# A change to a kernel

A Trainium2 kernel in raw Bass. Each change is traced through the code before it is run; then its result is given, and at the end why.

## The inputs

From the reference program:

~~~python
kernel_name = 'mk_perceiver_d1_seqx_r4_ab7ae9'
~~~

The reference program's inputs, by name, type and shape:

~~~text
x: float32 [1, 128, 256]
ctx_1024: float32 [1, 12544, 256]
L0_xattn_W: float32 [256, 256]
L0_xattn_b: float32 [256]
L0_attn_proj_w: float32 [256, 768]
L0_attn_proj_b: float32 [768]
L0_attn_filter_time: float32 [2, 1, 512, 256]
L0_ffn_norm_g: float32 [256]
L0_ffn_norm_b: float32 [256]
L0_ffn_slot_g: float32 [256]
L0_ffn_slot_b: float32 [256]
L0_ffn_scale: float32 [1]
L0_ffn_slot_embeds: float32 [16, 64, 256]
L0_ffn_Wg: float32 [16, 256, 512]
L0_ffn_bg: float32 [16, 512]
L0_ffn_Wu: float32 [16, 256, 512]
L0_ffn_bu: float32 [16, 512]
L0_ffn_Wd: float32 [16, 512, 256]
L0_ffn_bd: float32 [16, 256]
~~~

## The kernel

This version passes the check below. Parts that the changes do not touch are left out, as marked.

~~~python
import concourse.bass as bass
from concourse import mybir
from contextlib import ExitStack
def perceiver_kernel(nc, x, ctx_in, xattn_W, proj_w, proj_b, filter_time, norm_g, norm_b,
                     scale, slot_embeds, Wg, Wu, Wd, biases, columns, tables, out):
    fp32 = mybir.dt.float32
    fp32r = mybir.dt.float32r
    ALU = mybir.AluOpType
    ACT = mybir.ActivationFunctionType
    AX = mybir.AxisListType
    P = 128
    D = x.shape[2]
    DK = D // P
    KEYS = ctx_in.shape[1]
    TILES = KEYS // P
    GT = 4
    GROUPS = -(-TILES // GT)
    LAST = GROUPS - 1
    LAST_T = TILES - LAST * GT
    RING = 4
    LOOPS = (GROUPS - 5) // RING
    FIRST = 3
    ORDER = filter_time.shape[0]
    E, SL = slot_embeds.shape[0], slot_embeds.shape[1]
    F = Wg.shape[2]
    FC = F // P
    PAIRS = E * SL // P
    SLOTS = E * SL
    WSLOTS = 6
    EARLY = 2
    BSLOTS = 3
    PIECES = ((0, 1), (1, 4), (4, 8))
    FEED = 2 * EARLY
    EPS = 1e-5
    BIG = 3.0e38
    def tiles_of(g):
        return LAST_T if g == LAST else GT
    st = ExitStack()
    with st:
        def sem(name):
            return st.enter_context(nc.semaphore(name))
        def sb(name, shape, dt=fp32, where=st):
            return where.enter_context(nc.sbuf_tensor(name, shape, dt))
        bank = [st.enter_context(nc.psum_tensor(f"bank{i}", [P, 512], fp32)) for i in range(8)]
        tab = sb("tab", [P, 5, P])
        ident, dft_c, dft_s, inv_c, inv_s = (tab[:, i, :] for i in range(5))
        x_sb = sb("x_sb", [P, D])
        x1 = sb("x1", [P, D])
# ... lines 49 to 66 left out
        O = sb("O", [P, D + 2])
# ... lines 68 to 86 left out
        att = ExitStack()
        raw = sb("raw", [P, RING, GT, D], fp32, att)
        cT_hi = sb("cT_hi", [P, 2, DK, GT * P], fp32r, att)
        cT_lo = sb("cT_lo", [P, 2, DK, GT * P], fp32r, att)
        q_hi = sb("q_hi", [P, DK, P], fp32r, att)
        q_lo = sb("q_lo", [P, DK, P], fp32r, att)
        pre = ExitStack()
        W_sb = sb("W_sb", [P, DK, D], fp32, pre)
        WW = sb("WW", [P, DK, D], fp32, pre)
# ... lines 96 to 100 left out
        prob = sb("prob", [P, 2, GT * P], fp32, att)
        pT_hi = sb("pT_hi", [P, 2, GT * P], fp32r, att)
        pT_lo = sb("pT_lo", [P, 2, GT * P], fp32r, att)
        c_hi = sb("c_hi", [P, RING, GT, D + 2], fp32r, att)
        c_lo = sb("c_lo", [P, RING, GT, D], fp32r, att)
# ... lines 106 to 131 left out
        ld_pw = sem("ld_pw")
        ld_raw = [sem(f"ld_raw{i}") for i in range(RING)]
        ld_early = sem("ld_early")
        ld_wgu = [sem(f"ld_wgu{i}") for i in range(WSLOTS)]
# ... lines 136 to 144 left out
        ball_rdy, Wb_ps, Wb_rdy = sem("ball_rdy"), sem("Wb_ps"), sem("Wb_rdy")
        q_ps, qhi_rdy, q_rdy, s0_rdy = sem("q_ps"), sem("qhi_rdy"), sem("q_rdy"), sem("s0_rdy")
        stat_rdy = sem("stat_rdy")
        se_rdy, seT_ps, seT_rdy = sem("se_rdy"), sem("seT_ps"), sem("seT_rdy")
        gs_rdy = sem("gs_rdy")
        spec_ps, spec_rdy = sem("spec_ps"), sem("spec_rdy")
        cT_ps, cThi_rdy, cTlo_rdy = sem("cT_ps"), sem("cThi_rdy"), sem("cTlo_rdy")
        score_ps, negm_rdy = sem("score_ps"), sem("negm_rdy")
        prob_rdy, alpha_rdy = sem("prob_rdy"), sem("alpha_rdy")
        pT_ps, pThi_rdy, pTlo_rdy = sem("pT_ps"), sem("pThi_rdy"), sem("pTlo_rdy")
        chi_rdy, chi2_rdy, clo_rdy = sem("chi_rdy"), sem("chi2_rdy"), sem("clo_rdy")
        pv_ps, O_upd, one_set, l_rdy = (sem("pv_ps"), sem("O_upd"), sem("one_set"),
                                         sem("l_rdy"))
        proj_ps, v_rdy, freq_ps = sem("proj_ps"), sem("v_rdy"), sem("freq_ps")
# ... lines 159 to 170 left out
        ctx_v = ctx_in[0, :, :].rearrange("(p j) d -> p j d", p=P)
        def times(loop, static):
            return static if loop is None else loop * RING + static
        def twice(loop, static):
            return static if loop is None else loop * (2 * RING) + static
        def raw_count(loop, g):
            n = 16 * (g // RING + 1)
            return n if loop is None else loop * 16 + n
        def load_bias(eng, p):
            s = p % BSLOTS
            for a in range(2):
                eng.dma_start(bias[a * SL:(a + 1) * SL, s, :],
                              biases[2 * p + a:2 * p + a + 1, :].broadcast_to([SL, 2 * F + D])
                              ).then_inc(ld_bias[s], 16)
        def w_gu(slot, which, lo, hi):
            if slot < EARLY:
                return early_gu[:, which, 2 * slot + lo:2 * slot + hi, :, :]
            return late_gu[slot - EARLY][:, which, lo:hi, :, :]
        def w_d(slot, lo, hi):
            if slot < EARLY:
                return early_d[:, 2 * slot + lo:2 * slot + hi, :, :]
            return late_d[slot - EARLY][:, lo:hi, :, :]
        def load_hidden(eng, p):
            for i, w in enumerate((Wg, Wu)):
                eng.dma_start(w_gu(p % WSLOTS, i, 0, 2).rearrange("p e k f -> p (e k) f"),
                              w[2 * p:2 * p + 2, :, :].rearrange("e (k p) f -> p (e k) f", p=P)
                              ).then_inc(ld_wgu[p % WSLOTS], 16)
        def load_down(eng, p):
            eng.dma_start(w_d(p % WSLOTS, 0, 2).rearrange("p e c o -> p (e c) o"),
                          Wd[2 * p:2 * p + 2, :, :].rearrange("e (c p) o -> p (e c) o", p=P)
                          ).then_inc(ld_wd[p % WSLOTS], 16)
        XH_BANK = (4, 1)
        Q_BANK = (3, 4)
        def transpose_xh(pe, n):
            pe.wait_ge(xh_rdy, n + 1)
            for k in range(DK):
                last = nc.tensor.transpose(bank[XH_BANK[n]][:, k * P:(k + 1) * P], xh[:, k * P:(k + 1) * P], ident)
            last.then_inc(xhT_ps, 1)
        block = st.enter_context(nc.Block())
        @block.sync
        def _(sp):
            sp.dma_start(x_sb[:, :], x[0, :, :]).then_inc(ld_x, 16)
            sp.dma_start(W_sb[:, :, :], xattn_W.rearrange("(k p) d -> p k d", p=P)).then_inc(ld_W, 16)
            def load_rows(g):
                sp.dma_start(raw[:, g % RING, 0:tiles_of(g), :], ctx_v[:, g * GT:g * GT + tiles_of(g), :]
                             ).then_inc(ld_raw[g % RING], 16)
            load_rows(0)
            sp.wait_ge(ld_W, 16)
# ... lines 219 to 225 left out
            with sp.Fori(0, FEED) as n:
                for u in range(RING):
                    sp.wait_ge(score_ps, n * RING + (u + 1))
                    sp.wait_ge(clo_rdy, n * RING + (u + 1))
                    sp.dma_start(raw[:, u, :, :], ctx_v[:, bass.ds(n * (RING * GT) + (RING + u) * GT, GT), :]
                                 ).then_inc(ld_raw[u], 16)
                    if u < 2:
                        sp.dma_start(early_gu[:, u, bass.ds(n, 1), :, :].rearrange("p e k f -> p (e k) f"),
                                     (Wg, Wu)[u][bass.ds(n, 1), :, :].rearrange("e (k p) f -> p (e k) f", p=P)
                                     ).then_inc(ld_early, 16)
                    elif u == 2:
                        sp.dma_start(early_d[:, bass.ds(n, 1), :, :].rearrange("p e c o -> p (e c) o"),
                                     Wd[bass.ds(n, 1), :, :].rearrange("e (c p) o -> p (e c) o", p=P)
                                     ).then_inc(ld_early, 16)
            for g in range(RING * (FEED + 1), GROUPS):
                sp.wait_ge(score_ps, g - RING + 1)
                sp.wait_ge(clo_rdy, g - RING + 1)
                load_rows(g)
                if g == RING * (FEED + 1):
# ... lines 245 to 251 left out
            for p in range(BSLOTS):
                load_bias(sp, p)
            sp.wait_ge(clo_rdy, GROUPS)
            sp.wait_ge(score_ps, GROUPS)
            load_hidden(sp, EARLY)
            load_hidden(sp, EARLY + 1)
            sp.wait_ge(pv_ps, GROUPS)
            load_down(sp, EARLY)
            load_down(sp, EARLY + 1)
# ... lines 261 to 267 left out
            def reload_hidden(p):
                sp.wait_ge(up_ps, p - WSLOTS + 1)
                load_hidden(sp, p)
            def reload_down(p):
                sp.wait_ge(down_ps, p - WSLOTS + 1)
                load_down(sp, p)
            def reload_bias(p):
                sp.wait_ge(eout_rdy, p - BSLOTS + 1)
                load_bias(sp, p)
            for p in range(WSLOTS, PAIRS):
                reload_hidden(p)
                reload_down(p)
                reload_bias(p - WSLOTS + BSLOTS)
            for p in range(PAIRS - WSLOTS + BSLOTS, PAIRS):
                reload_bias(p)
            sp.wait_ge(res_rdy, 1)
            sp.dma_start(out[0, :, :], x1[:, :]).then_inc(st_out, 16)
            sp.wait_ge(st_out, 16)
        LT_BANK = (6, 7, 0)
        DISP_BANK = (2, 3, 1)
        SLOTS_AT = (((1, 0), (1, P)), ((4, 0), (5, 0)), ((5, 0), (1, 0)))
        UP_BANK = (2, 0)
        SE_BANK = (6, 3, 2, 6)
        @block.tensor
        def _(pe):
            def keep_busy(n):
                for _ in range(n):
                    nc.tensor.transpose(bank[0][:, 0:P], ident, ident)
            pe.wait_ge(idle_set, 1)
            for _ in range(3):
                nc.tensor.matmul(bank[7][:, 0:D], O[:, 0:P], O[:, 0:D], start=True, stop=True)
            def square_W(d):
                for e in range(DK):
                    last = nc.tensor.matmul(bank[6 + d][:, 0:D], W_sb[:, e, d * P:(d + 1) * P], W_sb[:, e, :],
                                            start=(e == 0), stop=(e == DK - 1))
                last.then_inc(WW_ps, 1)
            pe.wait_ge(ld_W, 16)
            square_W(0)
            pe.wait_ge(ld_ident, 16)
            transpose_xh(pe, 0)
            square_W(1)
            pe.wait_ge(ld_col, 16)
            for d in range(DK):
                for e in range(DK):
                    last = nc.tensor.matmul(bank[5][:, d:d + 1], W_sb[:, e, d * P:(d + 1) * P], col[:, 0, e:e + 1],
                                            start=(e == 0), stop=(e == DK - 1))
            last.then_inc(Wb_ps, 1)
            def spectrum(o):
                pe.wait_ge(ld_filt, 16)
                pe.wait_ge(ld_tab, 16)
                nc.tensor.matmul(bank[4 + o][:, 0:D], dft_s, filt[:, o, :], start=True, stop=True)
                nc.tensor.matmul(bank[4 + o][:, D:2 * D], dft_c, filt[:, o, :], start=True, stop=True
                                 ).then_inc(spec_ps, 1)
            def transpose_ctx(loop, g, slot, chunks=range(DK)):
                pe.wait_ge(ld_raw[slot], raw_count(loop, g))
                for h in chunks:
                    if loop is not None or g >= 1:
                        pe.wait_ge(cTlo_rdy, twice(loop, 2 * (g - 1) + h + 1))
                    for t in range(tiles_of(g) if loop is None else GT):
                        last = nc.tensor.transpose(bank[h][:, t * P:(t + 1) * P],
                                                   raw[:, slot, t, h * P:(h + 1) * P], ident)
                    last.then_inc(cT_ps, 1)
            def scores(loop, g, n):
                pe.wait_ge(cTlo_rdy, twice(loop, 2 * g + 2))
                if g == 0:
                    pe.wait_ge(q_rdy, DK)
                if g >= 2:
                    pe.wait_ge(negm_rdy, times(loop, g - 1))
                r = g % 2
                for h in range(DK):
                    nc.tensor.matmul(bank[2 + r][:, 0:n], q_hi[:, h, :], cT_hi[:, r, h, 0:n],
                                     start=(h == 0), stop=False)
                    nc.tensor.matmul(bank[2 + r][:, 0:n], q_hi[:, h, :], cT_lo[:, r, h, 0:n],
                                     start=False, stop=False)
                    last = nc.tensor.matmul(bank[2 + r][:, 0:n], q_lo[:, h, :], cT_hi[:, r, h, 0:n],
                                            start=False, stop=(h == DK - 1))
                last.then_inc(score_ps, 1)
            def transpose_prob(loop, g, nt):
                pe.wait_ge(prob_rdy, times(loop, g + 1))
                if g >= 2:
                    pe.wait_ge(pTlo_rdy, times(loop, g - 1))
                for t in range(nt):
                    last = nc.tensor.transpose(bank[4 + g % 2][:, t * P:(t + 1) * P],
                                               prob[:, g % 2, t * P:(t + 1) * P], ident)
                last.then_inc(pT_ps, 1)
            def weigh(loop, g, slot, nt):
                pe.wait_ge(pTlo_rdy, times(loop, g + 1))
                pe.wait_ge(clo_rdy, times(loop, g + 1))
                if g == 0:
                    pe.wait_ge(one_set, 1)
                if loop is not None or g >= 2:
                    pe.wait_ge(O_upd, times(loop, g - 1))
                r = g % 2
                for t in range(nt):
                    ph, pl = pT_hi[:, r, t * P:(t + 1) * P], pT_lo[:, r, t * P:(t + 1) * P]
                    nc.tensor.matmul(bank[6 + r][:, 0:D + 2], ph, c_hi[:, slot, t, :],
                                     start=(t == 0), stop=False)
                    nc.tensor.matmul(bank[6 + r][:, 0:D], ph, c_lo[:, slot, t, :],
                                     start=False, stop=False)
                    last = nc.tensor.matmul(bank[6 + r][:, 0:D + 2], pl, c_hi[:, slot, t, :],
                                            start=False, stop=(t == nt - 1))
                last.then_inc(pv_ps, 1)
            def step(loop, i):
                if i + 1 < GROUPS:
                    transpose_ctx(loop, i + 1, (i + 1) % RING)
                if i < GROUPS:
                    scores(loop, i, GT * P if loop is not None else tiles_of(i) * P)
                if 1 <= i <= GROUPS:
                    transpose_prob(loop, i - 1, GT if loop is not None else tiles_of(i - 1))
                if i >= 2:
                    weigh(loop, i - 2, (i - 2) % RING, GT if loop is not None else tiles_of(i - 2))
            transpose_ctx(None, 0, 0)
            pe.wait_ge(WW_rdy, DK)
            pe.wait_ge(xhT_rdy, 1)
            for d in range(DK):
                for k in range(DK):
                    nc.tensor.matmul(bank[Q_BANK[d]][:, 0:P], WW[:, k, d * P:(d + 1) * P],
                                     xhT[:, k, :], start=(k == 0), stop=(k == DK - 1))
            pe.wait_ge(Wb_rdy, 1)
            pe.wait_ge(ball_rdy, DK)
            for k in range(DK):
                nc.tensor.matmul(bank[3][:, P:P + 1], xhT[:, k, :], Wb[:, k:k + 1],
                                 start=(k == 0), stop=False)
            for k in range(DK):
                last = nc.tensor.matmul(bank[3][:, P:P + 1], b_all[:, k, :], col[:, 0, k:k + 1],
                                        start=False, stop=(k == DK - 1))
            last.then_inc(q_ps, 1)
            for i in range(FIRST):
                step(None, i)
            with pe.Fori(0, LOOPS) as n:
                for u in range(RING):
                    step(n, FIRST + u)
            for i in range(FIRST + RING * LOOPS, GROUPS + 2):
                step(None, i)
            pe.wait_ge(pTlo_rdy, GROUPS)
            for o in range(ORDER):
                spectrum(o)
            keep_busy(2)
            transpose_xh(pe, 1)
            keep_busy(4)
            pe.wait_ge(xhT_rdy, 2)
            pe.wait_ge(ld_pw, 32)
            def project(lo, hi, b):
                for k in range(DK):
                    last = nc.tensor.matmul(bank[b][:, 0:hi - lo], xhT[:, k, :], pw[:, k, lo:hi],
                                            start=(k == 0), stop=(k == DK - 1))
                last.then_inc(proj_ps, 1)
            def transpose_slots(n):
                k, half = n // 2, n % 2
                pe.wait_ge(se_rdy, 2 + half)
                if n == 3:
                    pe.wait_ge(seT_rdy, 1)
                for j in range(4):
                    last = nc.tensor.transpose(bank[SE_BANK[n]][:, j * P:(j + 1) * P],
                                               se[:, 4 * half + j, k * P:(k + 1) * P], ident)
                last.then_inc(seT_ps, 1)
            project(0, D, 2)
            project(D, 2 * D, 3)
            pe.wait_ge(spec_rdy, 2 * ORDER)
            for o in range(ORDER):
# ... lines 428 to 435 left out
                if o == 0:
                    project(2 * D, 3 * D, 7)
                else:
                    for n in range(4):
                        transpose_slots(n)
                    keep_busy(6)
            pe.wait_ge(z_rdy, 1)
            for k in range(DK):
                last = nc.tensor.transpose(bank[(7, 1)[k]][:, k * P:(k + 1) * P], xh[:, k * P:(k + 1) * P], ident)
            last.then_inc(zT_ps, 1)
            keep_busy(4)
            pe.wait_ge(xnT_rdy, DK)
            pe.wait_ge(seT_rdy, 4)
            def logits(n):
                lo, hi = PIECES[n]
                for k in range(DK):
                    last = nc.tensor.matmul(bank[3 + n][:, 0:(hi - lo) * P], xnT[:, k, :],
                                            seT[:, k, lo * P:hi * P], start=(k == 0), stop=(k == DK - 1))
                last.then_inc(L_ps, 1)
            def transpose_logits(n):
                lo, hi = PIECES[n]
                pe.wait_ge(L_rdy, n + 1)
                for c in range(lo, hi):
                    last = nc.tensor.transpose(bank[LT_BANK[n]][:, (c - lo) * P:(c - lo + 1) * P],
                                               comb[:, c * P:(c + 1) * P], ident)
                last.then_inc(LT_ps, 1)
            def transpose_dispatch(n):
                lo, hi = PIECES[n]
                pe.wait_ge(dT_rdy, n + 1)
                for c in range(lo, hi):
                    last = nc.tensor.transpose(bank[DISP_BANK[n]][:, (c - lo) * P:(c - lo + 1) * P],
                                               dT[:, c, :], ident)
                last.then_inc(disp_ps, 1)
            def gather(n):
                lo, hi = PIECES[n]
                pe.wait_ge(disp_rdy, n + 1)
                pe.wait_ge(xn_rdy, 1)
                for k in range(DK):
                    b, at = SLOTS_AT[n][k]
                    nc.tensor.matmul(bank[b][:, at:at + (hi - lo) * P], xn[:, k * P:(k + 1) * P],
                                     disp[:, lo * P:hi * P], start=True, stop=True).then_inc(slots_ps, 1)
            def combine_transpose(half):
                pe.wait_ge(cexp_rdy, half + 1)
                if half == 1:
                    pe.wait_ge(combT_rdy, 1)
                for j in range(4):
                    c = 4 * half + j
                    last = nc.tensor.transpose(bank[5][:, j * P:(j + 1) * P], comb[:, c * P:(c + 1) * P], ident)
                last.then_inc(combT_ps, 1)
            logits(0)
# ... lines 486 to 493 left out
            def hidden_of(p, which, b, done):
                s = p % WSLOTS
                if p < EARLY:
                    pe.wait_ge(ld_early, 16 * 3 * FEED)
                else:
                    pe.wait_ge(ld_wgu[s], 32)
                for k in range(DK):
                    for a in range(2):
                        last = nc.tensor.matmul(bank[b][a * SL:(a + 1) * SL, :],
                                                slotsT[:, k, p * P + a * SL:p * P + (a + 1) * SL],
                                                w_gu(s, which, a, a + 1)[:, 0, k, :], start=(k == 0), stop=(k == DK - 1))
                last.then_inc(done, 1)
# ... lines 506 to 518 left out
            def hidden_transpose(p):
                pe.wait_ge(hid_rdy, p + 1)
                if p >= 1:
                    pe.wait_ge(hidT_rdy, p)
                for c in range(FC):
                    last = nc.tensor.transpose(bank[3][:, c * P:(c + 1) * P], hid[:, c * P:(c + 1) * P], ident)
                last.then_inc(hidT_ps, 1)
            def mix_of(p):
                pe.wait_ge(eout_rdy, p + 1)
                if p == 0:
                    pe.wait_ge(combT_rdy, 2)
                last = nc.tensor.matmul(bank[1][:, 0:D], combT[:, p, :], eout[:, p % 2, :],
                                        start=(p == 0), stop=(p == PAIRS - 1))
                last.then_inc(mix_ps, 1)
# ... lines 533 to 564 left out
        def _(act):
            act.dma_start(ident, tables[:, 0, :]).then_inc(ld_ident, 16)
            act.dma_start(col[:, :, :], columns).then_inc(ld_col, 16)
            act.dma_start(scale_b[:, :], scale.rearrange("(a n) -> a n", a=1).broadcast_to([P, 1])
# ... lines 569 to 576 left out
            for h in range(DK):
                act.wait_ge(cT_ps, h + 1)
                nc.scalar.activation(cT_hi[:, 0, h, :], bank[h][:, :], ACT.Copy).then_inc(cThi_rdy, 1)
            act.wait_ge(q_ps, 1)
            for k in range(DK):
                nc.scalar.activation(q_hi[:, k, :], bank[Q_BANK[k]][:, 0:P], ACT.Identity,
                                     bias=nWb[:, k:k + 1]).then_inc(qhi_rdy, 1)
            def spectrum(o):
                act.wait_ge(spec_ps, o + 1)
                nc.scalar.activation(spec[:, o, 0:2, :].rearrange("p a d -> p (a d)"), bank[4 + o][:, :], ACT.Copy
                                     ).then_inc(spec_rdy, 1)
                nc.scalar.activation(spec[:, o, 2, :], bank[4 + o][:, 0:D], ACT.Copy, scale=-1.0
                                     ).then_inc(spec_rdy, 1)
            def ctx_hi(loop, g, n):
                for h in range(DK):
                    act.wait_ge(cT_ps, twice(loop, 2 * g + h + 1))
                    if g >= 2:
                        act.wait_ge(score_ps, times(loop, g - 1))
                    nc.scalar.activation(cT_hi[:, g % 2, h, 0:n], bank[h][:, 0:n], ACT.Copy
                                         ).then_inc(cThi_rdy, 1)
            def rows_hi(loop, g, slot, nt):
                act.wait_ge(ld_raw[slot], raw_count(loop, g))
                if loop is not None or g >= RING:
                    act.wait_ge(pv_ps, times(loop, g - RING + 1))
                nc.scalar.activation(c_hi[:, slot, nt // 2:nt, 0:D], raw[:, slot, nt // 2:nt, :], ACT.Copy
                                     ).then_inc(chi2_rdy, 1)
            def prob_hi(loop, g, n):
                act.wait_ge(pT_ps, times(loop, g + 1))
                if g >= 2:
                    act.wait_ge(pv_ps, times(loop, g - 1))
                nc.scalar.activation(pT_hi[:, g % 2, 0:n], bank[4 + g % 2][:, 0:n], ACT.Copy
                                     ).then_inc(pThi_rdy, 1)
            def exps(loop, g, n):
                act.wait_ge(negm_rdy, times(loop, g + 1))
                if g >= 2:
                    act.wait_ge(pT_ps, times(loop, g - 1))
                nc.scalar.activation(prob[:, g % 2, 0:n], nsc[:, g % 2, 0:n], ACT.Exp, scale=-1.0,
                                     bias=negm[:, g % RING:g % RING + 1]).then_inc(prob_rdy, 1)
                nc.scalar.activation(alpha[:, g % RING:g % RING + 1],
                                     negm[:, (g - 1) % RING:(g - 1) % RING + 1], ACT.Exp, scale=-1.0,
                                     bias=negm[:, g % RING:g % RING + 1]).then_inc(alpha_rdy, 1)
            def step(loop, i):
                full = loop is not None
                if i + 1 < GROUPS:
                    ctx_hi(loop, i + 1, (GT if full else tiles_of(i + 1)) * P)
                    rows_hi(loop, i + 1, (i + 1) % RING, GT if full else tiles_of(i + 1))
                if 1 <= i <= GROUPS:
                    prob_hi(loop, i - 1, (GT if full else tiles_of(i - 1)) * P)
                if i < GROUPS:
                    exps(loop, i, (GT if full else tiles_of(i)) * P)
            rows_hi(None, 0, 0, GT)
            ctx_hi(None, 1, GT * P)
            rows_hi(None, 1, 1, GT)
            ctx_hi(None, 2, GT * P)
            exps(None, 0, GT * P)
            rows_hi(None, 2, 2, GT)
            prob_hi(None, 0, GT * P)
            exps(None, 1, GT * P)
            for i in range(2, FIRST):
                step(None, i)
            with act.Fori(0, LOOPS) as n:
                for u in range(RING):
                    step(n, FIRST + u)
            for i in range(FIRST + RING * LOOPS, GROUPS + 1):
                step(None, i)
            for o in range(ORDER):
                spectrum(o)
            act.wait_ge(gs_rdy, 1)
            for n in range(4):
                act.wait_ge(seT_ps, n + 1)
                k, half = n // 2, n % 2
                nc.scalar.activation(seT[:, k, half * 512:(half + 1) * 512], bank[SE_BANK[n]][:, :],
                                     ACT.Identity, scale=col[:, 1, k:k + 1], bias=col[:, 2, k:k + 1]
                                     ).then_inc(seT_rdy, 1)
            act.wait_ge(zT_ps, 1)
            k = 1
            nc.scalar.activation(xnT[:, k, :], bank[1][:, k * P:(k + 1) * P], ACT.Identity,
                                 scale=col[:, 3, k:k + 1], bias=col[:, 4, k:k + 1]).then_inc(xnT_rdy, 1)
            def copy_logits(n):
                lo, hi = PIECES[n]
                act.wait_ge(L_ps, n + 1)
                act.wait_ge(L_rdy, n)
                nc.scalar.activation(comb[:, lo * P:hi * P], bank[3 + n][:, 0:(hi - lo) * P], ACT.Copy
                                     ).then_inc(L_rdy, 1)
            def exp_dispatch(n):
                lo, hi = PIECES[n]
                act.wait_ge(cmax_rdy, n + 1)
                for c in range(lo, hi):
                    last = nc.scalar.activation(dT[:, c, :], bank[LT_BANK[n]][:, (c - lo) * P:(c - lo + 1) * P],
                                                ACT.Exp, bias=cmax[:, c:c + 1], accum_out=csum[:, c:c + 1])
                last.then_inc(dexp_rdy, 1)
            def copy_slots(n):
                lo, hi = PIECES[n]
                b, at = SLOTS_AT[n][1]
                act.wait_ge(slots_ps, 2 * n + 2)
                nc.scalar.activation(slotsT[:, 1, lo * P:hi * P], bank[b][:, at:at + (hi - lo) * P], ACT.Copy
                                     ).then_inc(slots_rdy, 1)
# ... lines 674 to 678 left out
            def combine_copy(half):
                act.wait_ge(combT_ps, half + 1)
                act.wait_ge(disp_ps, 3)
                nc.scalar.activation(combT[:, 4 * half:4 * half + 4, :].rearrange("p j n -> p (j n)"),
                                     bank[5][:, :], ACT.Copy).then_inc(combT_rdy, 1)
# ... lines 684 to 704 left out
        def _(pool):
# ... lines 706 to 708 left out
            def power(n, dst, src, width):
                pool.wait_ge(var_rdy, n + 1)
                nc.gpsimd.tensor_tensor(dst, src, neg_half[:, 0:width], ALU.pow).then_inc(rstd_rdy, 1)
            power(0, rstd[:, 0:1], mv[:, 1:2], 1)
            def split_ctx(loop, g, slot, nt):
                pool.wait_ge(ld_raw[slot], raw_count(loop, g))
                if loop is not None or g >= RING:
                    pool.wait_ge(pv_ps, times(loop, g - RING + 1))
                nc.gpsimd.tensor_tensor(c_hi[:, slot, 0:nt // 2, 0:D], raw[:, slot, 0:nt // 2, :],
                                        zero[:, 0:1].unsqueeze(2).broadcast_to([P, nt // 2, D]), ALU.add
                                        ).then_inc(chi_rdy, 1)
                pool.wait_ge(chi_rdy, times(loop, g + 1))
                pool.wait_ge(chi2_rdy, times(loop, g + 1))
                nc.gpsimd.tensor_tensor(c_lo[:, slot, 0:nt, :], raw[:, slot, 0:nt, :],
                                        c_hi[:, slot, 0:nt, 0:D].bitcast(fp32), ALU.subtract
                                        ).then_inc(clo_rdy, 1)
            for g in range(RING):
                split_ctx(None, g, g, GT)
# ... lines 727 to 734 left out
        def _(dve):
            count = [0]
            def link(ins):
                count[0] += 1
                ins.then_inc(dve_n, 1)
                dve.wait_ge(dve_n, count[0])
            def mean_and_variance(src):
                link(nc.vector.bn_stats(stat6[:, :], src))
                link(nc.vector.bn_aggr(mv[:, :], stat6[:, :]))
            def norm(n, src, dst, done):
                mean_and_variance(src)
                nc.vector.tensor_scalar(mv[:, 1:2], mv[:, 1:2], EPS, None, ALU.add).then_inc(var_rdy, 1)
                dve.wait_ge(rstd_rdy, n + 1)
                nc.vector.tensor_scalar(dst, src, mv[:, 0:1], rstd[:, 0:1], ALU.subtract, ALU.mult
                                        ).then_inc(done, 1)
            nc.vector.memset(O[:, :], 0.0).then_inc(idle_set, 1)
            nc.vector.memset(negm[:, RING - 1:RING], BIG)
            nc.vector.memset(c_hi[:, :, :, D:D + 2].bitcast(fp32), 1.0).then_inc(one_set, 1)
            dve.wait_ge(ld_x, 16)
            norm(0, x_sb[:, :], xh[:, :], xh_rdy)
            dve.wait_ge(xhT_ps, 1)
            nc.vector.tensor_copy(xhT[:, :, :].rearrange("p k t -> p (k t)"), bank[XH_BANK[0]][:, 0:D]).then_inc(xhT_rdy, 1)
            dve.wait_ge(WW_ps, 2)
            nc.vector.tensor_scalar(WW[:, 1, :], bank[7][:, 0:D], -1.0, None, ALU.mult).then_inc(WW_rdy, 1)
            dve.wait_ge(Wb_ps, 1)
            nc.vector.tensor_copy(Wb[:, :], bank[5][:, 0:DK])
            nc.vector.tensor_scalar(nWb[:, :], bank[5][:, 0:DK], -1.0, None, ALU.mult).then_inc(Wb_rdy, 1)
            dve.wait_ge(ld_scale, 16)
            for i in (1, 2):
                last = nc.vector.tensor_scalar(col[:, i, :], col[:, i, :], scale_b[:, 0:1], None, ALU.mult)
            last.then_inc(gs_rdy, 1)
            def slot_stats(loop, j):
                if loop is None:
                    if j == 0:
                        dve.wait_ge(ld_se, 16)
                    nc.vector.bn_stats(se_stat[:, j, :], se[:, j, :]).then_inc(stat_rdy, 1)
                else:
                    nc.vector.bn_stats(se_stat[:, bass.ds(loop + j, 1), :].rearrange("p j s -> p (j s)"),
                                       se[:, bass.ds(loop + j, 1), :].rearrange("p j d -> p (j d)")
                                       ).then_inc(stat_rdy, 1)
            def slot_variance():
                dve.wait_ge(stat_rdy, PAIRS)
                for j in range(PAIRS):
                    last = nc.vector.bn_aggr(se_mv[:, j, :], se_stat[:, j, :])
                link(last)
                nc.vector.tensor_scalar(se_mv[:, :, 1], se_mv[:, :, 1], EPS, None, ALU.add).then_inc(var_rdy, 1)
            def slot_norm(lo, hi):
                for j in range(lo, hi):
                    last = nc.vector.tensor_scalar(se[:, j, :], se[:, j, :], se_mv[:, j, 0:1],
                                                   se_rstd[:, j:j + 1], ALU.subtract, ALU.mult)
                last.then_inc(se_rdy, 1)
            def ctx_lo(loop, g, n):
                for h in range(DK):
                    dve.wait_ge(cThi_rdy, twice(loop, 2 * g + h + 1))
                    nc.vector.tensor_tensor(cT_lo[:, g % 2, h, 0:n], bank[h][:, 0:n],
                                            cT_hi[:, g % 2, h, 0:n].bitcast(fp32), ALU.subtract
                                            ).then_inc(cTlo_rdy, 1)
            def running_max(loop, g, n):
                r = g % RING
                dve.wait_ge(score_ps, times(loop, g + 1))
                if g >= 1:
                    dve.wait_ge(negm_rdy, times(loop, g))
                if g >= 2:
                    dve.wait_ge(prob_rdy, times(loop, g - 1))
                nc.vector.tensor_scalar(nsc[:, g % 2, 0:n], bank[2 + g % 2][:, 0:n], s0[:, 0:1],
                                        negm[:, (g - 1) % RING:(g - 1) % RING + 1], ALU.subtract, ALU.min,
                                        accum_out=negm[:, r:r + 1]).then_inc(negm_rdy, 1)
            def prob_lo(loop, g, n):
                dve.wait_ge(pThi_rdy, times(loop, g + 1))
                nc.vector.tensor_tensor(pT_lo[:, g % 2, 0:n], bank[4 + g % 2][:, 0:n],
                                        pT_hi[:, g % 2, 0:n].bitcast(fp32), ALU.subtract).then_inc(pTlo_rdy, 1)
            def update_output(loop, g, ones=2):
                r = g % RING
                dve.wait_ge(alpha_rdy, times(loop, g + 1))
                dve.wait_ge(pv_ps, times(loop, g + 1))
                if g >= 1:
                    dve.wait_ge(O_upd, times(loop, g))
                nc.vector.scalar_tensor_tensor(out=O[:, 0:D + ones], in0=O[:, 0:D + ones],
                                               scalar=alpha[:, r:r + 1],
                                               in1=bank[6 + g % 2][:, 0:D + ones], op0=ALU.mult, op1=ALU.add
                                               ).then_inc(O_upd, 1)
            def step(loop, i):
                full = loop is not None
                if i + 1 < GROUPS:
                    ctx_lo(loop, i + 1, (GT if full else tiles_of(i + 1)) * P)
                if i < GROUPS:
                    running_max(loop, i, (GT if full else tiles_of(i)) * P)
                if 1 <= i <= GROUPS:
                    prob_lo(loop, i - 1, (GT if full else tiles_of(i - 1)) * P)
                if i >= 2:
                    if i - 2 < LAST - 1:
                        update_output(loop, i - 2)
            ctx_lo(None, 0, GT * P)
            dve.wait_ge(Wb_rdy, 1)
            for k in range(DK):
                dve.wait_ge(qhi_rdy, k + 1)
                nc.vector.scalar_tensor_tensor(out=q_lo[:, k, :], in0=bank[Q_BANK[k]][:, 0:P],
                                               scalar=nWb[:, k:k + 1], in1=q_hi[:, k, :].bitcast(fp32),
                                               op0=ALU.add, op1=ALU.subtract).then_inc(q_rdy, 1)
            nc.vector.tensor_copy(s0[:, :], bank[3][:, P:P + 1]).then_inc(s0_rdy, 1)
            dve.wait_ge(s0_rdy, 1)
            for i in range(FIRST):
                step(None, i)
                slot_stats(None, i)
            with dve.Fori(0, LOOPS) as n:
                for u in range(RING):
                    step(n, FIRST + u)
                    if u == 0:
                        slot_stats(n, FIRST)
            for i in range(FIRST + RING * LOOPS, GROUPS + 2):
                step(None, i)
            r = LAST % RING
            update_output(None, LAST - 1)
            dve.wait_ge(O_upd, LAST)
            dve.wait_ge(alpha_rdy, GROUPS)
            dve.wait_ge(pv_ps, GROUPS)
            nc.vector.scalar_tensor_tensor(out=lsum[:, :], in0=O[:, D:D + 1], scalar=alpha[:, r:r + 1],
                                           in1=bank[6 + LAST % 2][:, D:D + 1], op0=ALU.mult, op1=ALU.add
                                           ).then_inc(l_rdy, 1)
            dve.wait_ge(l_rdy, 1)
            nc.vector.reciprocal(linv[:, :], lsum[:, :]).then_inc(l_rdy, 1)
            update_output(None, LAST, 0)
            dve.wait_ge(O_upd, GROUPS)
            dve.wait_ge(l_rdy, 2)
            link(nc.vector.scalar_tensor_tensor(out=x1[:, :], in0=O[:, 0:D], scalar=linv[:, 0:1], in1=x_sb[:, :],
                                                op0=ALU.mult, op1=ALU.add))
            norm(1, x1[:, :], xh[:, :], xh_rdy)
            slot_variance()
            dve.wait_ge(xhT_ps, 2)
            nc.vector.tensor_copy(xhT[:, :, :].rearrange("p k t -> p (k t)"), bank[XH_BANK[1]][:, 0:D]).then_inc(xhT_rdy, 1)
            dve.wait_ge(ld_pw, 32)
            dve.wait_ge(proj_ps, 1)
            nc.vector.tensor_tensor(vbuf[:, 0, :], bank[2][:, 0:D], pb[:, 0:D], ALU.add).then_inc(v_rdy, 1)
            dve.wait_ge(rstd_rdy, 3)
            slot_norm(0, 2)
            for o in range(ORDER):
# ... lines 871 to 879 left out
                if o + 1 < ORDER:
# ... lines 881 to 883 left out
                    link(nc.vector.tensor_tensor(p_sb[:, 2 * D:3 * D], bank[7][:, 0:D], pb[:, 2 * D:3 * D],
                                                 ALU.add))
                else:
                    link(nc.vector.tensor_tensor(xn[:, :], bank[5][:, 0:D], p_sb[:, (o + 1) * D:(o + 2) * D],
                                                 ALU.mult))
# ... lines 889 to 902 left out
            def dispatch_max(n):
                lo, hi = PIECES[n]
                dve.wait_ge(LT_ps, n + 1)
                nc.vector.tensor_reduce(cmax[:, lo:hi],
                                        bank[LT_BANK[n]][:, 0:(hi - lo) * P].rearrange("p (j n) -> p j n", n=P),
                                        AX.X, ALU.max, negate=True).then_inc(cmax_rdy, 1)
            def dispatch_norm(n):
                lo, hi = PIECES[n]
                dve.wait_ge(dexp_rdy, n + 1)
                link(nc.vector.reciprocal(cinv[:, lo:hi], csum[:, lo:hi]))
                nc.vector.tensor_tensor(dT[:, lo:hi, :], dT[:, lo:hi, :],
                                        cinv[:, lo:hi].unsqueeze(2).broadcast_to([P, hi - lo, P]), ALU.mult
                                        ).then_inc(dT_rdy, 1)
            def dispatch_copy(n):
                lo, hi = PIECES[n]
                dve.wait_ge(disp_ps, n + 1)
                nc.vector.tensor_copy(disp[:, lo * P:hi * P], bank[DISP_BANK[n]][:, 0:(hi - lo) * P]
                                      ).then_inc(disp_rdy, 1)
            def copy_slots(n):
                lo, hi = PIECES[n]
                b, at = SLOTS_AT[n][0]
                if n == 0:
                    dve.wait_ge(slots_ps, 2)
                    nc.vector.tensor_copy(slotsT[:, :, lo * P:hi * P],
                                          bank[b][:, 0:DK * P].rearrange("p (k s) -> p k s", k=DK)
                                          ).then_inc(slots_rdy, 1)
                else:
                    dve.wait_ge(slots_ps, 2 * n + 1)
                    nc.vector.tensor_copy(slotsT[:, 0, lo * P:hi * P], bank[b][:, at:at + (hi - lo) * P]
                                          ).then_inc(slots_rdy, 1)
# ... lines 933 to 986 left out
def spectrum_tables(np, n):
    t = np.arange(n)[:, None]
    w = 2.0 * np.pi * (np.arange(n)[None, :] + 0.5) / (2 * n)
    c, s = np.cos(t * w), np.sin(t * w)
    return np.stack([np.eye(n), c, s, c.T / n, s.T / n], axis=1).astype(np.float32)
_INS = ['x', 'ctx_1024', 'L0_xattn_W', 'L0_attn_proj_w', 'L0_attn_proj_b', 'L0_attn_filter_time',
        'L0_ffn_norm_g', 'L0_ffn_norm_b', 'L0_ffn_scale', 'L0_ffn_slot_embeds', 'L0_ffn_Wg', 'L0_ffn_Wu', 'L0_ffn_Wd']
def kernel(**inputs):
# ... lines 995 to 1000 left out
    def add(name, a):
        arrays[name] = a
        args.append(nc.dram_tensor(name, a.shape, _mybir.dt.from_np(a.dtype), kind="ExternalInput").ap())
# ... lines 1004 to 1010 left out
    args.append(nc.dram_tensor("out_0_dram", (1, 128, 256), _mybir.dt.from_np(_np.dtype("float32")),
                               kind="ExternalOutput").ap())
    perceiver_kernel(nc, *args)
    return _run(nc, [arrays], core_ids=[0]).results[0]["out_0_dram"]
~~~

## The check

Each version is built for the chip and then run in the instruction-level simulator with its race detector on. The run must end, and the outputs must be finite and agree with the reference within bounds. A version can fail by a data race, a semaphore race, a deadlock, NaN or inf, wrong values, a read of memory that it has not written, or a refusal by the build. The simulator fills memory that was never written with NaN and refuses most reads of bytes that still belong to an earlier tile.

## Change 1, to the kernel above

~~~diff
--- before.py
+++ after.py
@@ -318,65 +318,90 @@
                 nc.tensor.matmul(bank[4 + o][:, 0:D], dft_s, filt[:, o, :], start=True, stop=True)
                 nc.tensor.matmul(bank[4 + o][:, D:2 * D], dft_c, filt[:, o, :], start=True, stop=True
                                  ).then_inc(spec_ps, 1)
-            def transpose_ctx(loop, g, slot, chunks=range(DK)):
-                pe.wait_ge(ld_raw[slot], raw_count(loop, g))
-                for h in chunks:
-                    if loop is not None or g >= 1:
-                        pe.wait_ge(cTlo_rdy, twice(loop, 2 * (g - 1) + h + 1))
-                    for t in range(tiles_of(g) if loop is None else GT):
-                        last = nc.tensor.transpose(bank[h][:, t * P:(t + 1) * P],
-                                                   raw[:, slot, t, h * P:(h + 1) * P], ident)
-                    last.then_inc(cT_ps, 1)
-            def scores(loop, g, n):
-                pe.wait_ge(cTlo_rdy, twice(loop, 2 * g + 2))
-                if g == 0:
+            def transpose_ctx(loop, g, j):
+                h, t = j // GT, j % GT
+                nt = GT if loop is not None else tiles_of(g)
+                if j == 0:
+                    pe.wait_ge(ld_raw[g % RING], raw_count(loop, g))
+                if t == 0 and (loop is not None or g >= 1):
+                    pe.wait_ge(cTlo_rdy, twice(loop, 2 * (g - 1) + h + 1))
+                if t < nt:
+                    last = nc.tensor.transpose(bank[h][:, t * P:(t + 1) * P],
+                                               raw[:, g % RING, t, h * P:(h + 1) * P], ident)
+                    if t == nt - 1:
+                        last.then_inc(cT_ps, 1)
+            def score(loop, g, j):
+                n = (GT if loop is not None else tiles_of(g)) * P
+                h, r = j // 3, g % 2
+                if j == 0 and g >= 2:
+                    pe.wait_ge(negm_rdy, times(loop, g - 1))
+                if j == 0 and g == 0:
                     pe.wait_ge(q_rdy, DK)
-                if g >= 2:
-                    pe.wait_ge(negm_rdy, times(loop, g - 1))
-                r = g % 2
-                for h in range(DK):
+                if j == 0 and loop is None and g == 1:
+                    pe.wait_ge(s0_rdy, 1)
+                if j % 3 == 0:
+                    pe.wait_ge(cThi_rdy, twice(loop, 2 * g + h + 1))
                     nc.tensor.matmul(bank[2 + r][:, 0:n], q_hi[:, h, :], cT_hi[:, r, h, 0:n],
                                      start=(h == 0), stop=False)
-                    nc.tensor.matmul(bank[2 + r][:, 0:n], q_hi[:, h, :], cT_lo[:, r, h, 0:n],
+                elif j % 3 == 1:
+                    nc.tensor.matmul(bank[2 + r][:, 0:n], q_lo[:, h, :], cT_hi[:, r, h, 0:n],
                                      start=False, stop=False)
-                    last = nc.tensor.matmul(bank[2 + r][:, 0:n], q_lo[:, h, :], cT_hi[:, r, h, 0:n],
+                else:
+                    pe.wait_ge(cTlo_rdy, twice(loop, 2 * g + h + 1))
+                    last = nc.tensor.matmul(bank[2 + r][:, 0:n], q_hi[:, h, :], cT_lo[:, r, h, 0:n],
                                             start=False, stop=(h == DK - 1))
-                last.then_inc(score_ps, 1)
-            def transpose_prob(loop, g, nt):
-                pe.wait_ge(prob_rdy, times(loop, g + 1))
-                if g >= 2:
-                    pe.wait_ge(pTlo_rdy, times(loop, g - 1))
-                for t in range(nt):
+                    if h == DK - 1:
+                        last.then_inc(score_ps, 1)
+            def transpose_prob(loop, g, t):
+                nt = GT if loop is not None else tiles_of(g)
+                if t == 0:
+                    pe.wait_ge(prob_rdy, times(loop, g + 1))
+                    if g >= 2:
+                        pe.wait_ge(pTlo_rdy, times(loop, g - 1))
+                if t < nt:
                     last = nc.tensor.transpose(bank[4 + g % 2][:, t * P:(t + 1) * P],
                                                prob[:, g % 2, t * P:(t + 1) * P], ident)
-                last.then_inc(pT_ps, 1)
-            def weigh(loop, g, slot, nt):
-                pe.wait_ge(pTlo_rdy, times(loop, g + 1))
-                pe.wait_ge(clo_rdy, times(loop, g + 1))
-                if g == 0:
-                    pe.wait_ge(one_set, 1)
-                if loop is not None or g >= 2:
-                    pe.wait_ge(O_upd, times(loop, g - 1))
-                r = g % 2
-                for t in range(nt):
-                    ph, pl = pT_hi[:, r, t * P:(t + 1) * P], pT_lo[:, r, t * P:(t + 1) * P]
+                    if t == nt - 1:
+                        last.then_inc(pT_ps, 1)
+            def weigh(loop, g, j):
+                nt = GT if loop is not None else tiles_of(g)
+                t, r, slot = j // 3, g % 2, g % RING
+                if t >= nt:
+                    return
+                if j == 0:
+                    pe.wait_ge(pTlo_rdy, times(loop, g + 1))
+                    pe.wait_ge(clo_rdy, times(loop, g + 1))
+                    if g == 0:
+                        pe.wait_ge(one_set, 1)
+                    if loop is not None or g >= 2:
+                        pe.wait_ge(O_upd, times(loop, g - 1))
+                ph, pl = pT_hi[:, r, t * P:(t + 1) * P], pT_lo[:, r, t * P:(t + 1) * P]
+                if j % 3 == 0:
                     nc.tensor.matmul(bank[6 + r][:, 0:D + 2], ph, c_hi[:, slot, t, :],
                                      start=(t == 0), stop=False)
+                elif j % 3 == 1:
                     nc.tensor.matmul(bank[6 + r][:, 0:D], ph, c_lo[:, slot, t, :],
                                      start=False, stop=False)
+                else:
                     last = nc.tensor.matmul(bank[6 + r][:, 0:D + 2], pl, c_hi[:, slot, t, :],
                                             start=False, stop=(t == nt - 1))
-                last.then_inc(pv_ps, 1)
+                    if t == nt - 1:
+                        last.then_inc(pv_ps, 1)
             def step(loop, i):
-                if i + 1 < GROUPS:
-                    transpose_ctx(loop, i + 1, (i + 1) % RING)
-                if i < GROUPS:
-                    scores(loop, i, GT * P if loop is not None else tiles_of(i) * P)
-                if 1 <= i <= GROUPS:
-                    transpose_prob(loop, i - 1, GT if loop is not None else tiles_of(i - 1))
-                if i >= 2:
-                    weigh(loop, i - 2, (i - 2) % RING, GT if loop is not None else tiles_of(i - 2))
-            transpose_ctx(None, 0, 0)
+                for j in range(6):
+                    if i < GROUPS:
+                        score(loop, i, j)
+                    if i + 1 < GROUPS:
+                        transpose_ctx(loop, i + 1, j)
+                for j in range(12):
+                    if i >= 2:
+                        weigh(loop, i - 2, j)
+                    if j < 2 and i + 1 < GROUPS:
+                        transpose_ctx(loop, i + 1, 6 + j)
+                    if 2 <= j < 6 and 1 <= i <= GROUPS:
+                        transpose_prob(loop, i - 1, j - 2)
+            for j in range(2 * GT):
+                transpose_ctx(None, 0, j)
             pe.wait_ge(WW_rdy, DK)
             pe.wait_ge(xhT_rdy, 1)
             for d in range(DK):
@@ -619,11 +644,12 @@
                 full = loop is not None
                 if i + 1 < GROUPS:
                     ctx_hi(loop, i + 1, (GT if full else tiles_of(i + 1)) * P)
-                    rows_hi(loop, i + 1, (i + 1) % RING, GT if full else tiles_of(i + 1))
                 if 1 <= i <= GROUPS:
                     prob_hi(loop, i - 1, (GT if full else tiles_of(i - 1)) * P)
                 if i < GROUPS:
                     exps(loop, i, (GT if full else tiles_of(i)) * P)
+                if i + 1 < GROUPS:
+                    rows_hi(loop, i + 1, (i + 1) % RING, GT if full else tiles_of(i + 1))
             rows_hi(None, 0, 0, GT)
             ctx_hi(None, 1, GT * P)
             rows_hi(None, 1, 1, GT)
@@ -783,8 +809,8 @@
                     last = nc.vector.tensor_scalar(se[:, j, :], se[:, j, :], se_mv[:, j, 0:1],
                                                    se_rstd[:, j:j + 1], ALU.subtract, ALU.mult)
                 last.then_inc(se_rdy, 1)
-            def ctx_lo(loop, g, n):
-                for h in range(DK):
+            def ctx_lo(loop, g, n, chunks=range(DK)):
+                for h in chunks:
                     dve.wait_ge(cThi_rdy, twice(loop, 2 * g + h + 1))
                     nc.vector.tensor_tensor(cT_lo[:, g % 2, h, 0:n], bank[h][:, 0:n],
                                             cT_hi[:, g % 2, h, 0:n].bitcast(fp32), ALU.subtract
@@ -816,9 +842,11 @@
             def step(loop, i):
                 full = loop is not None
                 if i + 1 < GROUPS:
-                    ctx_lo(loop, i + 1, (GT if full else tiles_of(i + 1)) * P)
+                    ctx_lo(loop, i + 1, (GT if full else tiles_of(i + 1)) * P, (0,))
                 if i < GROUPS:
                     running_max(loop, i, (GT if full else tiles_of(i)) * P)
+                if i + 1 < GROUPS:
+                    ctx_lo(loop, i + 1, (GT if full else tiles_of(i + 1)) * P, (1,))
                 if 1 <= i <= GROUPS:
                     prob_lo(loop, i - 1, (GT if full else tiles_of(i - 1)) * P)
                 if i >= 2:
~~~

### Trace

1. Inventory, in the diff's order.
   - PE `transpose_ctx(loop, g, j)`: one transpose per call, banks 0/1, `raw`, `cT_ps`.
   - PE `score(loop, g, j)`: one matmul per call, banks 2/3. It waits on `cThi_rdy` and `cTlo_rdy` per chunk, `negm_rdy`, `q_rdy` and a new `s0_rdy`. The cT_lo product moves last in each chunk.
   - PE `transpose_prob(loop, g, t)`: banks 4/5. `weigh(loop, g, j)`: banks 6/7.
   - PE `step` interleaves the four. The prologue calls `transpose_ctx(None, 0, j)` for j 0..7.
   - ACT `step`: `rows_hi` moves after `exps`.
   - DVE `ctx_lo` gains `chunks`. DVE `step` puts `running_max(i)` between chunks 0 and 1 of group i+1.

2. Are all pieces issued once? Context j 0..5 come from the first loop, and 6 and 7 from `6 + j` with `j < 2`. Prob t = 0..3 come from `j - 2`, and weigh j = 0..11 covers 4 tiles of 3 matmuls. For `LAST`, `t < nt` skips absent tiles and the increment sits on `t == nt - 1`, so each chunk or group still increments once. `weigh` returns for `t >= nt`. The waits at t == 0 are always reached. Counts therefore match the ACT and DVE waits: `cT_ps` 2g+h+1, `pT_ps` g+1, `pv_ps` g+1.

3. Can interleaving break an accumulation? The score group lives in bank 2+r, context transposes in 0/1, prob in 4/5, weigh in 6/7. The Trainium skill (PSUM) says a `first_mm` matmul clears bits only of its own bank on the quadrants it writes. `start=(h == 0)` appears only at j == 0, and `start=(t == 0)` only at weigh j == 0. At j = 3 the score matmul has h = 1, so start is False. No other opener enters banks 2/3 or 6/7 while a group is open, and the 12 weigh pieces of g complete before those of g+1.

4. Reads of cT_hi and cT_lo by `score`. At j = 0, `cThi_rdy >= 2g+1` covers chunk 0 of cT_hi, which j = 1 also reads. At j = 2, `cTlo_rdy >= 2g+1` covers cT_lo chunk 0. At j = 3 and 5 the counts are 2g+2. ACT increments h = 0 then 1 for each group. DVE still increments chunk 0, then chunk 1, of group i+1 before group i+2, so a count names one chunk. Group 7 in the loop's first trip: 15 and 16; one trip later `twice` adds 8, that is four groups. Correct.

5. Overwrites of cT. `ctx_hi(g)` waits `score_ps >= g-1`, so scores of g-2 are complete. The final increment is on the cT_lo product, after every matmul of that group; the skill's TensorE page has MATMULs complete in program order. DVE writes cT_lo after `cThi_rdy` for the same chunk, inheriting that order. Closed for both halves.

6. Banks 0/1. Transposes of g, chunk h, wait `cTlo_rdy >= 2(g-1)+h+1`. That DVE subtraction followed the ACT copy of the same bank through `cThi_rdy`. Both readers are finished before the write. The wait at j = 0 names bank 0 only and that at j = 4 bank 1, matching the first write of each.

7. What did the removed `cTlo_rdy >= 2g+2` at the top of `scores` also order? Group 1 writes bank 3, where column P holds the value read by `tensor_copy(s0, bank[3][:, P:P + 1])`. Formerly cTlo 4 came after that copy in DVE order. Now the first matmul waits only cThi 3, which does not cover it. The added `if j == 0 and loop is None and g == 1: pe.wait_ge(s0_rdy, 1)` does. Q reads of banks 3 and 4 by ACT and DVE are ordered by `q_rdy >= DK` at g = 0. Bank 4's first prob transpose comes later on PE. For g >= 2, `negm_rdy >= g-1` proves `running_max(g-2)` left bank 2+r.

8. Does the prologue block? PE step 0: score(0, 0) needs q_rdy 2 and cThi 1, both available from the lead-in. transpose(1, 0) needs cTlo 1, from `ctx_lo(None, 0)`. All of group 1's transposes are issued with no prob work in between. ACT does `ctx_hi(1)`, then `ctx_hi(2)`, needing score_ps 1 and cT_ps 5, 6. In PE step 1, score(1, 5) needs cTlo 4; DVE reaches it after `running_max(0)`, which needs score_ps 1, already given. Pieces 6 and 7 of group 2 precede `transpose_prob(0)` at j = 2, so ACT gets cT_ps 6, runs `exps(0)`, and prob_rdy reaches 1. No cycle.

9. A middle step i = 5.
   - PE score(5) needs cTlo 11, 12. DVE gives 12 in step 4 after `running_max(4)`, which needs score_ps 5 from PE step 4.
   - ACT `ctx_hi(6, 0)` needs cT_ps 13, given at piece 3, and score_ps 5. PE does not need cThi 13 in this step. cT_ps 14 needs weigh(3, 0) and (3, 1) first: pTlo 4, clo 4 and O_upd 2, all from DVE steps up to 4 and the Pool engine.
   - PE `transpose_prob(4)` needs prob_rdy 5, from ACT step 4, and pTlo 3.
   - DVE `running_max(5)` needs score_ps 6 and prob_rdy 4. `ctx_lo(6, 1)` needs cThi 14. `prob_lo(4)` needs pThi 5, which ACT produces without waiting for exps(5).
   - `update_output(3)` needs pv_ps 4, completed by PE step 5.
   
   Every wait points to an earlier step or an already issued piece.

10. Moved `rows_hi(i+1)`. It writes c_hi's upper tiles after `pv_ps >= i-2`, i.e. group i-3, the slot's former holder. Its `chi2_rdy` feeds Pool, then `clo_rdy`, needed by weigh(i+1) only two steps later. The raw reload waits `clo_rdy`, which follows Pool's wait on `chi2_rdy`, so ACT's later read stays protected. `score_ps` in the reload implies the raw transposes finished. SP's load of group g asks for score_ps and clo g-3, while PE first wants it at step g-1: no loop through SP.

11. `weigh` operands. `pTlo_rdy >= g+1`, `clo_rdy >= g+1` and `O_upd >= g-1` stand at j == 0, before the first matmul. `one_set` is waited at g = 0. pT_hi is overwritten only after `pv_ps >= g-1`, and pT_lo follows through pThi.

12. The tail. Step GROUPS issues weigh(GROUPS-2) with `transpose_prob(LAST)`; step GROUPS+1 issues weigh(LAST). `pTlo_rdy >= GROUPS` precedes `spectrum` into banks 4/5. Late loads wait `clo_rdy`, `score_ps` and `pv_ps` at GROUPS, each still on a final increment. The left-out lines are not needed for the `score_ps` and `pv_ps` counts.

13. Build rules: operands, shapes and dtypes are those already used. Only order and waits differ, and no memory is added. The changed addition order of score products alters only rounding.

14. Forecast: the version should pass. The riskiest new access is score(1, 0) writing bank 3 before cTlo 4, while DVE may still read s0. The `s0_rdy` wait closes it. Residual doubt lies in the longer cross-engine chain of step 9, where no cycle was found.

Verdict before the run: it passes the check (chance of passing: 91 in 100).

### Result

The version passed the check.

## Why change 1 passed

A near version failed with a data race:

~~~text
PsumBankConflict: PSUM bank conflict (core 0): PE WRITE(bank3) and the earlier DVE READ(bank3) both use PSUM bank 3, partitions 0-31, and nothing orders them: the earlier instruction is DVE instruction #18 and engine PE is only synchronized with DVE instructions through #17.
Prior Instruction I-1438 : DVE TensorCopy out=[dt.float32@s0_set:[[1, 128], [1, 1]]] in=[dt.float32@bank3_set+128:[[512, 128], [1, 1]]]  update:S[s0_rdy]++1
[cut]
~~~

From that version to this one:

~~~diff
--- before.py
+++ after.py
@@ -338,4 +338,6 @@
                 if j == 0 and g == 0:
                     pe.wait_ge(q_rdy, DK)
+                if j == 0 and loop is None and g == 1:
+                    pe.wait_ge(s0_rdy, 1)
                 if j % 3 == 0:
                     pe.wait_ge(cThi_rdy, twice(loop, 2 * g + h + 1))
~~~

The easiest place to break is `score(None, 1, 0)`, which opens a group in bank 3. DVE still has to read column P of that bank with `nc.vector.tensor_copy(s0[:, :], bank[3][:, P:P + 1])`.

In the passing kernel, `scores` began with `pe.wait_ge(cTlo_rdy, twice(loop, 2 * g + 2))`. For g = 1 that asks for 4. DVE issues the third and fourth subtractions, those of group 1, after the copy and after its own `dve.wait_ge(s0_rdy, 1)`, so the wait covered the copy.

The new first matmul waits only for `cThi_rdy` at 3, an ACT count. The `cTlo_rdy` waits PE has met by then reach 2, and `q_rdy` at 2 covers only the two q_lo instructions before the copy. The added `pe.wait_ge(s0_rdy, 1)` orders the copy itself.

The near version lacks exactly that pair of lines. Its message names a PE write of bank 3 against `DVE TensorCopy` #18 with `update:S[s0_rdy]++1`, with PE synchronized only through #17. The deciding rule is the Trainium skill's PSUM page: two engines must be kept apart by bank × quadrant, whatever the columns. The message enforces the same rule.

On a chip. No chip run of this version is shown, and a pass in the simulator leaves that open.

The trace in hindsight. The forecast was right. Step 7 decided it: it named the removed `cTlo_rdy >= 2g+2`, the s0 read in column P of bank 3 and the `s0_rdy` wait, and the near version's message confirms that pair.

Step 10 has one false count: "needed by weigh(i+1) only two steps later". `rows_hi(i+1)` is issued in step i and `weigh(i+1)` in step i+3, three steps later; the conclusion stands. The other recounted values agree with the code, among them 15 and 16 for group 7, and 11 to 14 at i = 5.

The pass settles, for the simulator, step 14's doubt about a cycle in the chain of step 9. Step 10 also rests on left-out lines: the `split_ctx` calls printed stop at group 3, and Pool's calls for later groups, which give the later `clo_rdy` counts, are not shown. The change does not touch them.

To carry over. When a wait at the head of a PSUM accumulation is split into later or narrower waits, list every earlier reader of that bank on another engine that the old count covered through that engine's order. Check that a wait before the first new write still covers each one, even where the columns read belong to another value.
